# A change to a kernel

A Trainium2 kernel in raw Bass. Each change is traced through the code before it is run; then its result is given, and at the end why.

## The inputs

From the reference program:

~~~python
kernel_name = 'mk_flamingo_gated_d1_seqx_r8_2be15c'
~~~

The reference program's inputs, by name, type and shape:

~~~text
x: float32 [8, 128, 128]
ctx_1024: float32 [8, 128, 128]
g_xattn: float32 [1]
g_ffn: float32 [1]
L0_xattn_Wq: float32 [128, 128]
L0_xattn_bq: float32 [128]
L0_xattn_Wkv: float32 [128, 256]
L0_xattn_bkv: float32 [256]
L0_xattn_Wout: float32 [128, 128]
L0_xattn_bout: float32 [128]
L0_ffn_Wg: float32 [8, 128]
L0_ffn_W1: float32 [8, 512, 128]
L0_ffn_b1: float32 [8, 512]
L0_ffn_Wo: float32 [128, 256]
L0_ffn_bo: float32 [128]
~~~

## The kernel

This version passes the check below. Parts that the changes do not touch are left out, as marked.

~~~python
import concourse.bass as bass
from concourse import mybir
from contextlib import ExitStack
def flamingo_gated_block(nc, x, cT, pack1, wqkv, pack2, w1t, w1s, out):
    fp32, fp32r, u32 = mybir.dt.float32, mybir.dt.float32r, mybir.dt.uint32
    ALU, ACT, AX = mybir.AluOpType, mybir.ActivationFunctionType, mybir.AxisListType
    P, T, D = x.shape
    NH = 16
    HD = D // NH
    HG = 4
    GP = P // HG
    SCALE = float(HD) ** -0.5
    _, NE, H2 = w1t.shape
    HH = H2 // 2
    LN_EPS, TOP_EPS = 1e-5, 1e-9
    PAIRS = NE // 2
    VB = 265
    es = ExitStack()
    with es:
        def sb(name, shape, dt=fp32):
            return es.enter_context(nc.sbuf_tensor(name, shape, dt))
# ... lines 22 to 30 left out
        ident = pk1[:, 0:128]
        bqc, bkc, bvc = pk1[:, 129:130], pk1[:, 130:131], pk1[:, 131:132]
        gates = pk1[:, 132:134]
        wout = pk2[:, 0:128]
# ... lines 35 to 42 left out
        tanh_g = sb("tanh_g", [P, 2])
        wqs = sb("wqs", [D, D])
        bqs = sb("bqs", [D, 1])
        bvl = sb("bvl", [D, P])
        wout_t = sb("wout_t", [D, D])
        woT = sb("woT", [P, 2, D])
        wgc = sb("wgc", [D, NE])
        wg_hi = sb("wg_hi", [D, NE], fp32r)
        wg_lo = sb("wg_lo", [D, NE], fp32r)
# ... lines 52 to 63 left out
        q_stack = sb("q_stack", [P, HG, T, P], fp32r)
        k_stack = sb("k_stack", [P, HG, T, P], fp32r)
# ... lines 66 to 69 left out
        o_sb = sb("o_sb", [P, 2, 2 * P])
# ... lines 71 to 73 left out
        x1 = xs
        stats2 = sb("stats2", [P, T, 6])
        mv2 = sb("mv2", [P, T, 2])
        var2 = sb("var2", [P, T])
# ... lines 78 to 90 stand in the diff
        r2 = sb("r2", [P, RB])
        w2 = sb("w2", [P, RB, 2])
        eq8 = sb("eq8", [P, 2, RB, NE])
        comb = sb("comb", [P, T, NE])
        scomb = sb("scomb", [P, T])
        table = sb("table", [P, 1])
# ... lines 97 to 99 left out
        gl = sb("gl", [P, NE - 1, HH])
        gacc = sb("gacc", [P, 2, HH])
        gsum = sb("gsum", [P, 2, HH])
        gb = sb("gb", [P, HH])
        bo_share = sb("bo_share", [P, RB, D])
        gT = sb("gT", [P, 2, 2, P])
# ... lines 106 to 111 stand in the diff
        out_stored = [sem(f"out_stored{n}") for n in range(2)]
        row_loaded = [sem(f"row_loaded{n}") for n in range(2)]
# ... lines 114 to 116 left out
        pack2_loaded = sem("pack2_loaded")
# ... lines 118 to 130 left out
        pe_xn2_turned = sem("pe_xn2_turned")
        pe_logits = sem("pe_logits")
# ... lines 133 to 135 left out
        act_tanh = sem("act_tanh")
        act_k_ones = sem("act_k_ones")
        act_xT = sem("act_xT")
        act_q_high = sem("act_q_high")
        act_k_high = sem("act_k_high")
        act_v = sem("act_v")
        act_max_row = sem("act_max_row")
        act_probs = sem("act_probs")
        act_values = sem("act_values")
        act_attended = sem("act_attended")
        act_x_high = sem("act_x_high")
        act_logits = sem("act_logits")
        act_router_exp = sem("act_router_exp")
# ... lines 149 to 151 left out
        act_gated = sem("act_gated")
# ... lines 153 to 159 left out
        dve_k_low = sem("dve_k_low")
        dve_out_weights = sem("dve_out_weights")
# ... lines 162 to 164 left out
        dve_maxima = sem("dve_maxima")
        dve_attended = sem("dve_attended")
        dve_x1 = sem("dve_x1")
# ... lines 168 to 173 left out
        dve_result = sem("dve_result")
        pool_constants = sem("pool_constants")
        pool_q_zeroed = sem("pool_q_zeroed")
        pool_v_zeroed = sem("pool_v_zeroed")
# ... lines 178 to 192 left out
        def on(t):
            return 0 <= t < T
# ... lines 195 to 198 left out
        def v_slot(t, half, k):
            cells = v_pad[:, :, :].rearrange("p b c -> p (b c)")
# ... lines 201 to 226 stand in the diff
            sp.dma_start(wproj[:, :], wqkv).then_inc(wqkv_loaded, 16)
            sp.dma_start(pk1[:, :], pack1).then_inc(pack1_loaded, 16)
            sp.dma_start(xs[:, 2:4], x[:, 2:4]).then_inc(x_loaded[1], 16)
            sp.dma_start(xs[:, 4:8], x[:, 4:8]).then_inc(x_loaded[2], 16)
            sp.dma_start(pk2[:, :], pack2).then_inc(pack2_loaded, 16)
# ... lines 232 to 253 left out
            def maxima_stacked(t):
                sp.wait_ge(act_max_row, t + 1)
                sp.dma_start(q_stack[3:128:32, :, t, :].bitcast(fp32),
                             max_row[:, t % 2, :].bitcast(fp32)).then_inc(row_loaded[t % 2], 16)
            w1_in(0)
            keys_stacked(0)
            queries_stacked(0)
            keys_stacked(1)
# ... lines 262 to 269 stand in the diff
                if t < 4:
                    w1_in(t)
            for t in range(T):
                sp.wait_ge(dve_result, t + 1)
# ... lines 274 to 277 left out
        def _(pool):
# ... lines 279 to 319 left out
            def second_norm(t):
                pool.wait_ge(dve_variance2, t + 1)
                nc.gpsimd.tensor_tensor(rstd2[:, t:t + 1], var2[:, t:t + 1], half_pow[:, 0:1],
                                        ALU.pow).then_inc(pool_rstd2, 1)
                pool.wait_ge(pool_rstd2, t + 1)
                if t == 0:
                    pool.wait_ge(pool_constants, 3)
                if t >= 2:
                    pool.wait_ge(pe_xn2_turned, t - 1)
                nc.gpsimd.tensor_scalar(xn2[:, t % 2, 0:D - 1], x1[:, t, 0:D - 1], mv2[:, t, 0:1], rstd2[:, t:t + 1],
                                        ALU.subtract, ALU.mult).then_inc(pool_xn2, 1)
            def expert_added(t, e):
                pool.wait_ge(dve_gated, NE * t + e + 1)
                if e > 1:
# ... lines 334 to 339 stand in the diff
                if b:
                    pool.wait_ge(pool_bias_residual, 2 * b)
                nc.gpsimd.tensor_tensor(bo_share[:, 0:t1 - t0, :], rep(bob_t[:, :], t1 - t0),
                                        bc(scomb[:, t0:t1], D), ALU.mult).then_inc(pool_bias_residual, 1)
# ... lines 344 to 350 stand in the diff
                                            ALU.add).then_inc(pool_residual, 1)
                if on(i - 2):
                    second_norm(i - 2)
                if 0 <= i < NE - 2:
                    w1_centred(i + 2)
# ... lines 356 to 375 stand in the diff
            act.dma_start(cts[:, 0:4], cT[:, 0:4]).then_inc(ctx_loaded[0], 16)
            act.dma_start(cts[:, 4:T], cT[:, 4:T]).then_inc(ctx_loaded[1], 16)
            def keys_high(n):
                t0, t1 = BATCH[n]
                act.wait_ge(pe_k_projected, n + 1)
                nc.scalar.activation(flat(k_hi[:, t0:t1, :]), ps[:, KB[n], 0:(t1 - t0) * P], ACT.Identity,
                                     bias=bkc).then_inc(act_k_high, 1)
            def inputs_turned(n):
                t0, t1 = BATCH[n]
                act.wait_ge(pe_xn_turned, n + 1)
                nc.scalar.copy(flat(xT[:, t0:t1, :]), ps[:, XB, 0:(t1 - t0) * P]).then_inc(act_xT, 1)
            def queries_high(n):
                t0, t1 = BATCH[n]
                act.wait_ge(pe_q_projected, n + 1)
                nc.scalar.activation(flat(q_hi[:, t0:t1, :]), ps[:, QB, 0:(t1 - t0) * P], ACT.Identity,
                                     bias=bqs[:, :]).then_inc(act_q_high, 1)
            def values_in(n):
                t0, t1 = BATCH[n]
                act.wait_ge(pe_v_projected, n + 1)
                nb = 2 * (t1 - t0)
                nc.scalar.copy(v_heads(2 * t0, nb)[:, :, :, 0:HD],
                               ps[:, VPB[n], 0:(t1 - t0) * P].rearrange("p (b k c) -> p b k c", b=nb,
                                                                       c=HD)).then_inc(act_v, 1)
            def exp(t, half):
                act.wait_ge(pe_scores, 2 * t + half + 1)
                if t >= 2:
                    act.wait_ge(pe_values, 2 * (t - 2) + half + 1)
                nc.scalar.activation(probs[:, t % 2, half, :, :], ps[:, SCB:SCB + 2, :], ACT.Exp).then_inc(act_probs, 1)
            def values_out(t):
# ... lines 405 to 417 stand in the diff
                    act.wait_ge(row_loaded[t % 2], 16 * (t // 2))
                nc.scalar.copy(max_row[:, t % 2, :], ps[0:NH, TMB, 0:P]).then_inc(act_max_row, 1)
            def attended_out(t):
                act.wait_ge(pe_attended_turned, t + 1)
                if t >= 2:
                    act.wait_ge(pe_attention_out, t - 1)
# ... lines 424 to 434 stand in the diff
            def sigmoid(n):
                if n >= 3:
                    act.wait_ge(dve_gated, 2 * (n - 2))
                b = pair_bank(n)
                if n < HALF_FORM:
                    act.wait_ge(pe_hidden, n + 1)
                    nc.scalar.activation(sig[:, n % 3, :, :], ps[:, b:b + 2, HH:H2], ACT.Tanh,
                                         scale=0.5).then_inc(act_half_sigmoids, 1)
                    act.wait_ge(act_half_sigmoids, n + 1)
                    nc.scalar.activation(sig[:, n % 3, :, :], sig[:, n % 3, :, :], ACT.Copy, bias=0.5,
                                         scale=0.5).then_inc(act_sigmoids, 1)
                    return
                for k, e in enumerate(((0, 2),) if n < LAST else ((0, 1), (1, 2))):
                    act.wait_ge(pe_hidden, n + 1 + k)
                    nc.scalar.activation(sig[:, n % 3, e[0]:e[1], :], ps[:, b + e[0]:b + e[1], HH:H2],
                                         ACT.Sigmoid).then_inc(act_sigmoids, 1)
            def hidden_out(t):
# ... lines 452 to 458 stand in the diff
                    last = nc.scalar.activation(flat(k_stack[:, g, t0:t1, :]), idle[:, 0:(t1 - t0) * P], ACT.Copy,
                                                bias=1.0)
                last.then_inc(act_k_ones, 1)
# ... lines 462 to 465 left out
            nc.scalar.activation(tanh_g[:, :], gates, ACT.Tanh).then_inc(act_tanh, 1)
# ... lines 467 to 469 left out
            queries_high(0)
            act.wait_ge(dve_v_zeroed, 1)
            keys_high(1)
            values_in(0)
            inputs_turned(1)
# ... lines 475 to 505 stand in the diff
                if on(i - 3):
# ... lines 507 to 521 stand in the diff
        def _(dve):
            chain = [0]
            def link(ins):
                chain[0] += 1
                ins.then_inc(dve_chain, 1)
                dve.wait_ge(dve_chain, chain[0])
            def statistics(n):
                tiles = range(*BATCH[n])
                dve.wait_ge(x_loaded[n], 16)
                for t in tiles:
                    last = nc.vector.bn_stats(stats[:, t, :], xs[:, t, :])
                link(last)
                for t in tiles:
                    last = nc.vector.bn_aggr(mv[:, t, :], stats[:, t, :])
# ... lines 536 to 541 left out
            def keys_low(n):
                t0, t1 = BATCH[n]
                dve.wait_ge(act_k_high, n + 1)
                nc.vector.scalar_tensor_tensor(flat(k_lo[:, t0:t1, :]), ps[:, KB[n], 0:(t1 - t0) * P], bkc,
                                               flat(k_hi[:, t0:t1, :]).bitcast(fp32), ALU.add,
                                               ALU.subtract).then_inc(dve_k_low, 1)
            def queries_low(n):
                t0, t1 = BATCH[n]
                dve.wait_ge(act_q_high, n + 1)
                nc.vector.scalar_tensor_tensor(flat(q_lo[:, t0:t1, :]), ps[:, QB, 0:(t1 - t0) * P], bqs[:, :],
                                               flat(q_hi[:, t0:t1, :]).bitcast(fp32), ALU.add,
# ... lines 553 to 564 stand in the diff
                o = ps[:, ATB, 0:2 * P].rearrange("p (k c) -> p k c", c=GP)[:, :, 0:2 * (HD + 1)].rearrange(
# ... lines 566 to 570 left out
                nc.vector.tensor_tensor(att[:, t % 2, :].rearrange("p (k h c) -> p k h c", h=2, c=HD),
                                        o[:, :, :, 0:HD], rd.unsqueeze(3).to_broadcast([P, NH // 2, 2, HD]),
                                        ALU.mult).then_inc(dve_attended, 1)
            def residual(t):
                dve.wait_ge(pe_attention_out, t + 1)
                if t == 0:
                    dve.wait_ge(pool_residual, 1)
                nc.vector.tensor_tensor(x1[:, t, :], ps[:, ATB, 0:D], x1[:, t, :], ALU.add).then_inc(dve_x1, 1)
                dve.wait_ge(dve_x1, t + 1)
                link(nc.vector.bn_stats(stats2[:, t, :], x1[:, t, :]))
                link(nc.vector.bn_aggr(mv2[:, t, :], stats2[:, t, :]))
                nc.vector.tensor_scalar(var2[:, t:t + 1], mv2[:, t, 1:2], LN_EPS, None,
# ... lines 583 to 589 stand in the diff
                n = t1 - t0
                for k in stages:
                    if k > 0:
                        dve.wait_ge(dve_routed, ROUTE_STAGES * b + k)
                    if k == 0:
                        dve.wait_ge(act_logits, t1)
                        for m in range(n):
                            last = nc.vector.max(top8[:, m, :], lg[:, t0 + m, :])
                    elif k == 1:
                        for m in range(n):
                            nc.vector.max_index(idx8[:, m, :], top8[:, m, :], lg[:, t0 + m, :])
                        last = nc.vector.tensor_tensor(dif8[:, 0:n, :], top8[:, 0:n, :], bc(top8[:, 0:n, 0], 8),
# ... lines 602 to 607 stand in the diff
                    elif k == 3:
                        for c in range(2):
                            nc.vector.tensor_tensor(eq8[:, c, 0:n, :], rep(iota8, n), bc(idxf[:, 0:n, c], NE),
                                                    ALU.is_equal)
                        last = nc.vector.scalar_tensor_tensor(den2[:, 0:n], sum8[:, 0:n], TOP_EPS, s2[:, 0:n],
                                                              ALU.mult, ALU.add)
                    elif k == 4:
                        last = nc.vector.reciprocal(r2[:, 0:n], den2[:, 0:n])
                    elif k == 5:
                        last = nc.vector.tensor_tensor(w2[:, 0:n, :], exp8[:, 0:n, 0:2], bc(r2[:, 0:n], 2), ALU.mult)
                    elif k == 6:
                        nc.vector.tensor_tensor(scomb[:, t0:t1], w2[:, 0:n, 0], w2[:, 0:n, 1], ALU.add)
                        for c in range(2):
                            last = nc.vector.tensor_tensor(eq8[:, c, 0:n, :], eq8[:, c, 0:n, :],
                                                           bc(w2[:, 0:n, c], NE), ALU.mult)
                    else:
                        last = nc.vector.tensor_tensor(comb[:, t0:t1, :], eq8[:, 0, 0:n, :], eq8[:, 1, 0:n, :],
# ... lines 625 to 655 left out
            def experts_sum(t):
                if t >= 2:
                    dve.wait_ge(pe_gated_turned, t - 1)
                if t < T - 1:
                    dve.wait_ge(dve_part_sums, t + 1)
                    dve.wait_ge(pool_experts_added, (NE - 3) * (t + 1))
                    nc.vector.tensor_tensor(gsum[:, t % 2, :], gb[:, :], gacc[:, t % 2, :],
                                            ALU.add).then_inc(dve_gated_sums, 1)
                else:
                    dve.wait_ge(dve_part_sums, T + 1)
                    link(nc.vector.tensor_tensor(gb[:, :], gb[:, :], gl[:, NE - 3, :], ALU.add))
                    dve.wait_ge(dve_gated, NE * T)
                    nc.vector.tensor_tensor(gsum[:, t % 2, :], gb[:, :], gl[:, NE - 2, :],
                                            ALU.add).then_inc(dve_gated_sums, 1)
            def result(t):
                dve.wait_ge(pool_bias_residual, 2 * (route_of(t) + 1))
# ... lines 672 to 678 stand in the diff
            dve.wait_ge(wqkv_loaded, 16)
            nc.vector.tensor_scalar(wqs[:, :], wproj[:, 0:D], SCALE, None, ALU.mult).then_inc(dve_wq_scaled, 1)
# ... lines 681 to 684 left out
            nc.vector.tensor_scalar(bqs[:, :], bqc, SCALE, None, ALU.mult).then_inc(dve_bq_scaled, 1)
            statistics(1)
            keys_low(0)
            dve.wait_ge(dve_bq_scaled, 1)
            queries_low(0)
# ... lines 690 to 715 stand in the diff
                                                   ALU.add).then_inc(dve_bout_scaled, 1)
                if i == 1:
                    nc.vector.tensor_scalar(woT[:, :, :].rearrange("p k d -> p (k d)"), wo_in, tanh_g[:, 1:2], None,
                                            ALU.mult).then_inc(dve_ffn_weights, 1)
                    nc.vector.tensor_scalar(bob_t[:, :], bob, tanh_g[:, 1:2], None,
                                            ALU.mult).then_inc(dve_ffn_weights, 1)
# ... lines 722 to 725 left out
                if i > FIRST_PAIR_SLOT:
                    if pairs_of(i)[0] % PAIRS == 0:
                        experts_sum(pairs_of(i)[0] // PAIRS - 1)
                    gated(pairs_of(i)[0])
                if on(i - 1):
                    attended(i - 1)
# ... lines 732 to 754 stand in the diff
            result(T - 1)
        @block.tensor
        def _(pe):
            mm = nc.tensor.matmul
            def keys(n):
                t0, t1 = BATCH[n]
                if n == 0:
                    pe.wait_ge(wqkv_loaded, 16)
                    pe.wait_ge(ctx_loaded[0], 16)
                if n == 2:
                    pe.wait_ge(ctx_loaded[1], 16)
                    pe.wait_ge(dve_k_low, 1)
                mm(ps[:, KB[n], 0:(t1 - t0) * P], wproj[:, D:2 * D], flat(cts[:, t0:t1, :]), start=True,
                   stop=True).then_inc(pe_k_projected, 1)
# ... lines 769 to 775 stand in the diff
                last.then_inc(pe_v_projected, 1)
            def inputs_turned(n):
                t0, t1 = BATCH[n]
                if n == 0:
                    pe.wait_ge(pack1_loaded, 16)
                    pe.wait_ge(dve_xn, 2)
                else:
                    pe.wait_ge(pool_xn, t1 - 2)
                    pe.wait_ge(act_xT, n)
                for t in range(t0, t1):
                    last = nc.tensor.transpose(ps[:, XB, (t - t0) * P:(t - t0 + 1) * P], xn[:, t, :], ident)
                last.then_inc(pe_xn_turned, 1)
            def queries(n):
                t0, t1 = BATCH[n]
                pe.wait_ge(act_xT, n + 1)
                if n == 0:
                    pe.wait_ge(dve_wq_scaled, 1)
                else:
                    pe.wait_ge(dve_q_low, n)
                mm(ps[:, QB, 0:(t1 - t0) * P], wqs[:, :], flat(xT[:, t0:t1, :]), start=True,
                   stop=True).then_inc(pe_q_projected, 1)
            def max_scores(t, half):
                n = 2 * t + half
                if half == 0:
                    for b in range(3):
# ... lines 801 to 812 stand in the diff
                pe.wait_ge(dve_maxima, 2 * (t + 1))
                if t == 0:
                    pe.wait_ge(dve_k_low, 2)
                else:
                    pe.wait_ge(act_max_row, t)
                nc.tensor.transpose(ps[:, TMB, 0:P], neg_max[:, t % 2, :], ident).then_inc(pe_maxima_turned, 1)
            def scores(t, half):
                n = 2 * t + half
# ... lines 821 to 827 stand in the diff
                    for b in range(2):
                        r = slice(GP * (2 * half + b), GP * (2 * half + b + 1))
                        last = mm(ps[:, SCB + b, P * g:P * (g + 1)], k_stack[r, g, t, :], q_stack[r, g, t, :],
                                  start=True, stop=True)
                last.then_inc(pe_scores, 1)
            def weighted(t, half):
                pe.wait_ge(act_probs, 2 * t + half + 1)
                if half == 0:
                    if t == 0:
                        pe.wait_ge(pool_v_ones, 1)
# ... lines 838 to 845 stand in the diff
                                  probs[:, t % 2, half, gp, P * r:P * (r + 1)], start=(half == 0 and gp == 0),
                                  stop=(half == 1 and gp == 1))
                last.then_inc(pe_values, 1)
            def values_turned(t):
                pe.wait_ge(act_values, t + 1)
                if t == 0:
                    pe.wait_ge(dve_bout_scaled, 1)
                else:
                    pe.wait_ge(dve_x1, t)
                for k in range(2):
                    last = nc.tensor.transpose(ps[:, ATB, P * k:P * (k + 1)], o_sb[:, t % 2, P * k:P * (k + 1)], ident)
                last.then_inc(pe_values_turned, 1)
            def attended_turned(t):
                pe.wait_ge(dve_attended, t + 1)
                nc.tensor.transpose(ps[:, ATB, 0:P], att[:, t % 2, :], ident).then_inc(pe_attended_turned, 1)
            def attention_out(t):
                pe.wait_ge(act_attended, t + 1)
# ... lines 863 to 880 stand in the diff
                    pe.wait_ge(dve_x_low, t + 1)
                if n == 0:
                    pe.wait_ge(dve_maxima, 2 * T)
# ... lines 884 to 890 stand in the diff
                if t == 0:
                    pe.wait_ge(pool_w1_low, 2 * j + 2)
                for e in (2 * j, 2 * j + 1):
                    o = ps[:, pair_bank(n) + e % 2, :]
                    mm(o, x_hi[:, t, :], w_hi[:, e, :], start=True, stop=False)
                    mm(o, x_hi[:, t, :], w_lo[:, e, :], start=False, stop=False)
                    last = mm(o, x_lo[:, t, :], w_hi[:, e, :], start=False, stop=True)
                    if n == LAST and e % 2 == 0:
                        last.then_inc(pe_hidden, 1)
                last.then_inc(pe_hidden, 1)
            def down(t):
# ... lines 902 to 935 stand in the diff
            queries(0)
            keys(1)
# ... lines 938 to 949 stand in the diff
                    weighted(i - 1, 0)
# ... lines 951 to 970 stand in the diff
                    second_norm_turned(i - 3)
                if on(i + 2):
# ... lines 973 to 994 stand in the diff
def kernel(**inputs):
    import numpy as np
# ... lines 997 to 1000 left out
    T, P, D = x.shape
    Wkv, bkv = f["L0_xattn_Wkv"], f["L0_xattn_bkv"]
    W1, b1, Wo, Wg = f["L0_ffn_W1"], f["L0_ffn_b1"], f["L0_ffn_Wo"], f["L0_ffn_Wg"]
    NE, H2, _ = W1.shape
# ... lines 1005 to 1045 left out
~~~

## The check

Each version is built for the chip and then run in the instruction-level simulator with its race detector on. The run must end, and the outputs must be finite and agree with the reference within bounds. A version can fail by a data race, a semaphore race, a deadlock, NaN or inf, wrong values, a read of memory that it has not written, or a refusal by the build. The simulator fills memory that was never written with NaN and refuses most reads of bytes that still belong to an earlier tile. The race detector takes semaphore waits and drains, with what follows from them, as order. Queue order serves between TensorE's matmuls and transposes, except in the row-tile case below; on another engine it does not order a compute instruction's write after an earlier compute instruction's read, whatever the distance. It also counts as data races, when nothing orders them, two engines on one PSUM bank and 32-partition quadrant, reads included; two matmuls from different row tiles of one tiling mode into one bank and quadrant; and two Pool instructions in which different Q7 cores both read or both write the same 16 partitions, the cores being counted from each operand's start partition. A wait on an engine's compute instruction covers its earlier compute instructions. Most reads of SBUF or PSUM bytes last written under another tensor's name are refused, padding included.

## Change 1, to the kernel above

~~~diff
--- before.py
+++ after.py
@@ -78,13 +78,14 @@
         rstd2 = sb("rstd2", [P, T])
         xn2 = sb("xn2", [P, 2, D])
         x_hi, x_lo = q_hi, q_lo
-        RB = 3
+        RB = 4
         lg = sb("lg", [P, T, NE])
         top8 = sb("top8", [P, RB, 8])
         idx8 = sb("idx8", [P, RB, 8], u32)
         idxf = sb("idxf", [P, RB, 2])
         dif8 = sb("dif8", [P, RB, 8])
         exp8 = sb("exp8", [P, RB, 8])
+        neg8 = sb("neg8", [P, RB, 8])
         sum8 = sb("sum8", [P, RB])
         s2 = sb("s2", [P, RB])
         den2 = sb("den2", [P, RB])
@@ -106,6 +107,9 @@
         y = sb("y", [P, 2, D])
         ps = es.enter_context(nc.psum_tensor("ps", [P, 8, 512], fp32))
         MXB, SCB, PVB, ATB, TMB = 0, 2, 4, 5, 6
+        values_at, norm_at, down_at = ps[:, PVB, 0:2 * P], ps[:, PVB, 2 * P:3 * P], ps[:, PVB, 3 * P:4 * P]
+        logits_at = ps[:, PVB, 2 * P:2 * P + NE]
+        turned_at = ps[:, ATB, 2 * P:4 * P]
         x_loaded = [sem(f"x_loaded{n}") for n in range(3)]
         ctx_loaded = [sem(f"ctx_loaded{n}") for n in range(2)]
         w1_loaded = [sem(f"w1_loaded{n}") for n in range(4)]
@@ -201,26 +205,27 @@
             at = t * 2 * VB + 256 * half + GP * k
             return cells[:, at:at + GP]
         BATCH = ((0, 2), (2, 4), (4, 8))
-        KB, VPB, QB, XB = (7, 6, 7), (2, 3, 2), 4, 5
-        FILL = (16, (3, 2), (2, 3), (1, 2))
+        KB, VPB, QB, XB = (7, 6, 7), (2, 3, 5), 4, 5
+        FILL = {"start": 16, "front": 2, "lead": 4, 0: (3, 4), 1: (2, 2), 2: (2, 2), 3: (2, 2), 4: (2, 2)}
         LAST = T * PAIRS - 1
         LAST_ADDED = 3
         FIRST_PAIR_SLOT = 5
-        EARLY = 12
-        HALF_FORM = 14
-        steps = range(-2, T + 3)
-        ROUTED = ((0, 2), (2, 5), (5, 8))
+        LATE = 2 * (T - FIRST_PAIR_SLOT)
+        HALF_FORM = LATE
+        ROUTED = ((0, 2), (2, 4), (4, 8))
         ROUTE_STAGES = 8
-        ROUTE_LAST = {EARLY: range(0, 2), EARLY + 1: (2, 3), EARLY + 2: (4, 5), EARLY + 3: (6, 7)}
+        ROUTE_LAST = {LATE + 7: (0, 1), LATE + 8: (2, 3), LATE + 9: (4, 5, 6, 7)}
         def route_of(t):
             return [b for b, (t0, t1) in enumerate(ROUTED) if t0 <= t < t1][0]
         def pairs_of(i):
             first = 2 * (i - FIRST_PAIR_SLOT)
-            return (first, first + 1) if i >= FIRST_PAIR_SLOT else ()
+            return (first, first + 1) if FIRST_PAIR_SLOT <= i < T else ()
         def pair_bank(n):
-            return (0, 6)[n % 2] if n < 6 else (2, 0, 6)[(n - 6) % 3]
+            return (0, 6)[n % 2] if n < LATE else (2, 0, 6)[(n - LATE) % 3]
         def pair_before(n):
-            return n - 2 if n < 6 else {6: -1, 7: 4, 8: 5}.get(n, n - 3)
+            return n - 2 if n < LATE else {LATE: -1, LATE + 1: LATE - 2, LATE + 2: LATE - 1}.get(n, n - 3)
+        def max_bank(t, half):
+            return SCB if t < 2 and half == 1 else MXB
         @block.sync
         def _(sp):
             sp.dma_start(xs[:, 0:2], x[:, 0:2]).then_inc(x_loaded[0], 16)
@@ -262,8 +267,8 @@
             queries_stacked(1)
             w1_in(1)
             maxima_stacked(0)
+            maxima_stacked(1)
             keys_stacked(2)
-            maxima_stacked(1)
             queries_stacked(2)
             for t in range(2, T):
                 maxima_stacked(t)
@@ -334,6 +339,11 @@
                     pool.wait_ge(pool_experts_added, (NE - 3) * t + e - 1)
                 nc.gpsimd.tensor_tensor(gacc[:, t % 2, :], gacc[:, t % 2, :], gl[:, e - 1, :],
                                         ALU.add).then_inc(pool_experts_added, 1)
+            def pair_added(n):
+                t, j = n // PAIRS, n % PAIRS
+                for e in (2 * j, 2 * j + 1):
+                    if 1 <= e < (NE - 2 if t < T - 1 else LAST_ADDED + 1):
+                        expert_added(t, e)
             def bias_residual(b):
                 t0, t1 = ROUTED[b]
                 pool.wait_ge(dve_routed, ROUTE_STAGES * (b + 1))
@@ -344,7 +354,7 @@
                 pool.wait_ge(pool_bias_residual, 2 * b + 1)
                 nc.gpsimd.tensor_tensor(x1[:, t0:t1, :], x1[:, t0:t1, :], bo_share[:, 0:t1 - t0, :],
                                         ALU.add).then_inc(pool_bias_residual, 1)
-            for i in steps:
+            for i in range(T + 1):
                 if i == 1:
                     pool.wait_ge(dve_bout_scaled, 1)
                     nc.gpsimd.tensor_tensor(x1[:, :, :], xs[:, :, :], rep(bout_t[:, :], T),
@@ -356,20 +366,16 @@
                 for e in {0: (0,), 1: (1,), 2: (2,), 3: (3, 4), 4: (5,), 5: (6,), 6: (7,)}.get(i, ()):
                     w1_low(e)
                 for n in pairs_of(i):
-                    t, j = n // PAIRS, n % PAIRS
-                    for e in (2 * j, 2 * j + 1):
-                        if 1 <= e < NE - 2:
-                            expert_added(t, e)
-                if i == T + 1:
+                    pair_added(n)
+                if i == T - 1:
                     bias_residual(0)
-                if i == T + 2:
+            for n in range(LATE, T * PAIRS):
+                pair_added(n)
+                if n == LATE + 2:
                     bias_residual(1)
-            for n in range(EARLY, T * PAIRS):
-                t, j = n // PAIRS, n % PAIRS
-                for e in (2 * j, 2 * j + 1):
-                    if 1 <= e < (NE - 2 if t < T - 1 else LAST_ADDED + 1):
-                        expert_added(t, e)
-                if n == EARLY + 4:
+                if n == LATE + 3:
+                    second_norm(T - 1)
+                if n == LATE + 11:
                     bias_residual(2)
         @block.scalar
         def _(act):
@@ -405,13 +411,13 @@
                 act.wait_ge(pe_values, 2 * (t + 1))
                 if t >= 2:
                     act.wait_ge(pe_values_turned, t - 1)
-                nc.scalar.copy(o_sb[:, t % 2, :], ps[:, PVB, 0:2 * P]).then_inc(act_values, 1)
+                nc.scalar.copy(o_sb[:, t % 2, :], values_at).then_inc(act_values, 1)
             def x_high(t):
                 if t == 0:
                     for n in range(3):
                         act.wait_ge(q_stacked[n], 48)
                 act.wait_ge(pe_xn2_turned, t + 1)
-                nc.scalar.copy(x_hi[:, t, :], ps[:, PVB, 0:P]).then_inc(act_x_high, 1)
+                nc.scalar.copy(x_hi[:, t, :], norm_at).then_inc(act_x_high, 1)
             def maxima_row(t):
                 act.wait_ge(pe_maxima_turned, t + 1)
                 if t >= 2:
@@ -424,11 +430,16 @@
                 nc.scalar.copy(attT[:, t % 2, :], ps[:, ATB, 0:P]).then_inc(act_attended, 1)
             def logits_out(t):
                 act.wait_ge(pe_logits, t + 1)
-                nc.scalar.copy(lg[:, t, :], ps[:, PVB, 0:NE]).then_inc(act_logits, 1)
+                nc.scalar.copy(lg[:, t, :], logits_at).then_inc(act_logits, 1)
             def router_exp(b):
                 act.wait_ge(dve_routed, ROUTE_STAGES * b + 2)
                 n = ROUTED[b][1] - ROUTED[b][0]
-                nc.scalar.activation(exp8[:, 0:n, :], dif8[:, 0:n, :], ACT.Exp).then_inc(act_router_exp, 1)
+                if b < 2:
+                    nc.scalar.activation(exp8[:, 0:n, :], dif8[:, 0:n, :], ACT.Exp).then_inc(act_router_exp, 1)
+                else:
+                    nc.scalar.activation(exp8[:, 0:n, :], dif8[:, 0:n, :], ACT.Sigmoid)
+                    nc.scalar.activation(neg8[:, 0:n, :], dif8[:, 0:n, :], ACT.Sigmoid,
+                                         scale=-1.0).then_inc(act_router_exp, 1)
             def w1_high(e):
                 act.wait_ge(pool_w1_centred, e + 1)
                 nc.scalar.copy(w_hi[:, e, :], w1[:, e, :]).then_inc(act_w1_high, 1)
@@ -452,7 +463,7 @@
                 act.wait_ge(pe_gated_turned, t + 1)
                 if t >= 2:
                     act.wait_ge(pe_ffn_out, t - 1)
-                nc.scalar.copy(gT[:, t % 2, :, :], ps[:, 4, 0:2 * P]).then_inc(act_gated, 1)
+                nc.scalar.copy(gT[:, t % 2, :, :], turned_at).then_inc(act_gated, 1)
             def keys_ones(n):
                 t0, t1 = BATCH[n]
                 for g in range(HG):
@@ -475,31 +486,29 @@
             queries_high(1)
             values_in(1)
             keys_ones(2)
-            for i in steps:
-                if i == -2:
-                    keys_high(2)
-                    inputs_turned(2)
-                if i == -1:
-                    queries_high(2)
-                    act.wait_ge(pool_v_zeroed, 1)
-                    values_in(2)
-                if on(i):
-                    exp(i, 0)
+            keys_high(2)
+            maxima_row(0)
+            inputs_turned(2)
+            queries_high(2)
+            maxima_row(1)
+            act.wait_ge(pool_v_zeroed, 1)
+            values_in(2)
+            for i in range(T):
+                exp(i, 0)
                 if on(i - 1):
                     values_out(i - 1)
                 if i == FIRST_PAIR_SLOT:
                     router_exp(0)
-                if i == T:
+                if i == T - 1:
                     router_exp(1)
-                if i >= FIRST_PAIR_SLOT:
+                if pairs_of(i):
                     sigmoid(pairs_of(i)[0])
-                if on(i):
-                    exp(i, 1)
+                exp(i, 1)
                 if on(i - 3):
                     x_high(i - 3)
                 if on(i + 2):
                     maxima_row(i + 2)
-                if i >= FIRST_PAIR_SLOT:
+                if pairs_of(i):
                     sigmoid(pairs_of(i)[1])
                 if on(i - 1):
                     attended_out(i - 1)
@@ -507,15 +516,26 @@
                     logits_out(i - 3)
                 for e in {0: (0, 1), 1: (2, 3), 2: (4,), 3: (5,), 4: (6,), 5: (7,)}.get(i, ()):
                     w1_high(e)
-            for n in range(EARLY, T * PAIRS):
+            nc.scalar.activation(table[:, :], tanh_g[:, 0:1], ACT.Sigmoid)
+            values_out(T - 1)
+            for n in range(LATE, T * PAIRS):
                 sigmoid(n)
-                if n == EARLY:
+                if n == LATE:
+                    x_high(T - 3)
+                if n == LATE + 1:
+                    attended_out(T - 1)
+                    logits_out(T - 3)
+                if n == LATE + 2:
+                    x_high(T - 2)
+                if n == LATE + 3:
+                    logits_out(T - 2)
+                if n == LATE + 5:
+                    x_high(T - 1)
+                if n == LATE + 6:
+                    logits_out(T - 1)
+                if n == LATE + 7:
                     router_exp(2)
-                if n == HALF_FORM - 1:
-                    nc.scalar.activation(table[:, :], tanh_g[:, 0:1], ACT.Sigmoid)
-                if n in (EARLY, EARLY + 1):
-                    hidden_out(n - EARLY)
-                elif n > EARLY + 1 and n % PAIRS == 2:
+                if n % PAIRS == 2:
                     hidden_out(n // PAIRS - 1)
             hidden_out(T - 1)
         @block.vector
@@ -553,12 +573,13 @@
                                                ALU.subtract).then_inc(dve_q_low, 1)
             def maxima(t, half):
                 dve.wait_ge(pe_max_scores, 2 * t + half + 1)
+                b = max_bank(t, half)
                 if half == 0 and t >= 2:
                     dve.wait_ge(pe_maxima_turned, t - 1)
                 if half == 0 and t == 0:
                     dve.wait_ge(pool_constants, 3)
                 nc.vector.tensor_reduce(neg_max[:, t % 2, 8 * half:8 * half + 8].rearrange("p (b g) -> p b g", b=2),
-                                        ps[:, MXB:MXB + 2, :].rearrange("p b (g j) -> p b g j", g=HG),
+                                        ps[:, b:b + 2, :].rearrange("p b (g j) -> p b g j", g=HG),
                                         AX.X, ALU.max, negate=True).then_inc(dve_maxima, 1)
             def attended(t):
                 dve.wait_ge(pe_values_turned, t + 1)
@@ -583,7 +604,7 @@
                                         ALU.add).then_inc(dve_variance2, 1)
             def x_low(t):
                 dve.wait_ge(act_x_high, t + 1)
-                nc.vector.tensor_tensor(x_lo[:, t, :], ps[:, PVB, 0:P], x_hi[:, t, :].bitcast(fp32),
+                nc.vector.tensor_tensor(x_lo[:, t, :], norm_at, x_hi[:, t, :].bitcast(fp32),
                                         ALU.subtract).then_inc(dve_x_low, 1)
             def route(b, stages):
                 t0, t1 = ROUTED[b]
@@ -602,6 +623,9 @@
                                                        ALU.subtract)
                     elif k == 2:
                         dve.wait_ge(act_router_exp, b + 1)
+                        if b == 2:
+                            link(nc.vector.reciprocal(neg8[:, 0:n, :], neg8[:, 0:n, :]))
+                            link(nc.vector.tensor_tensor(exp8[:, 0:n, :], exp8[:, 0:n, :], neg8[:, 0:n, :], ALU.mult))
                         nc.vector.tensor_reduce(sum8[:, 0:n], exp8[:, 0:n, :], AX.X, ALU.add)
                         nc.vector.tensor_copy(idxf[:, 0:n, :], idx8[:, 0:n, 0:2])
                         last = nc.vector.tensor_tensor(s2[:, 0:n], exp8[:, 0:n, 0], exp8[:, 0:n, 1], ALU.add)
@@ -672,7 +696,7 @@
                 dve.wait_ge(pe_ffn_out, t + 1)
                 if t >= 2:
                     dve.wait_ge(out_stored[t % 2], 16 * (t // 2))
-                nc.vector.tensor_tensor(y[:, t % 2, :], ps[:, 5, 0:D], x1[:, t, :], ALU.add).then_inc(dve_result, 1)
+                nc.vector.tensor_tensor(y[:, t % 2, :], down_at, x1[:, t, :], ALU.add).then_inc(dve_result, 1)
             nc.vector.memset(idle[:, :], 0.0).then_inc(dve_idle_zeroed, 1)
             nc.vector.memset(v_pad[:, 0:T, :], 0.0).then_inc(dve_v_zeroed, 1)
             statistics(0)
@@ -690,26 +714,25 @@
             statistics(2)
             keys_low(1)
             queries_low(1)
-            for i in steps:
-                if i == -2:
-                    maxima(0, 0)
+            for t in range(2):
+                maxima(t, 0)
+                maxima(t, 1)
+            keys_low(2)
+            maxima(2, 0)
+            queries_low(2)
+            dve.wait_ge(pack2_loaded, 16)
+            dve.wait_ge(act_tanh, 1)
+            nc.vector.tensor_scalar(wout_t[:, :], wout, tanh_g[:, 0:1], None, ALU.mult).then_inc(dve_out_weights, 1)
+            nc.vector.tensor_scalar(bvl[:, :], ident, 0.0, bvc, ALU.mult, ALU.add).then_inc(dve_out_weights, 1)
+            for i in range(T):
                 if on(i - 2):
                     residual(i - 2)
-                if i == -1:
-                    keys_low(2)
                 if i == FIRST_PAIR_SLOT:
                     route(0, range(0, 2))
-                if i == T:
+                if i == T - 1:
                     route(1, range(0, 2))
                 if on(i + 2):
                     maxima(i + 2, 1)
-                if i == -1:
-                    queries_low(2)
-                    dve.wait_ge(pack2_loaded, 16)
-                    dve.wait_ge(act_tanh, 1)
-                    nc.vector.tensor_scalar(wout_t[:, :], wout, tanh_g[:, 0:1], None,
-                                            ALU.mult).then_inc(dve_out_weights, 1)
-                    nc.vector.tensor_scalar(bvl[:, :], ident, 0.0, bvc, ALU.mult, ALU.add).then_inc(dve_out_weights, 1)
                 if i == 0:
                     dve.wait_ge(pe_value_bias, 1)
                     nc.vector.scalar_tensor_tensor(bout_t[:, :], boutb, tanh_g[:, 0:1], ps[:, ATB, 0:D], ALU.mult,
@@ -732,23 +755,30 @@
                 if i == FIRST_PAIR_SLOT:
                     route(0, range(2, ROUTE_STAGES))
                     gated(pairs_of(i)[0])
-                if i == T:
+                if i == T - 1:
                     route(1, range(2, ROUTE_STAGES))
                 if on(i + 3):
                     maxima(i + 3, 0)
                 if on(i - 3):
                     x_low(i - 3)
-                if i >= FIRST_PAIR_SLOT:
+                if pairs_of(i):
                     gated(pairs_of(i)[1])
-            for n in range(EARLY, T * PAIRS):
+            residual(T - 2)
+            for n in range(LATE, T * PAIRS):
                 gated(n)
+                if n % PAIRS == 0:
+                    experts_sum(n // PAIRS - 1)
+                if n == LATE:
+                    attended(T - 1)
+                    x_low(T - 3)
+                if n == LATE + 2:
+                    residual(T - 1)
+                    x_low(T - 2)
+                if n == LATE + 5:
+                    x_low(T - 1)
                 if n in ROUTE_LAST:
                     route(2, ROUTE_LAST[n])
-                if n % PAIRS == 0:
-                    experts_sum(n // PAIRS - 1)
-                if n in (EARLY + 1, EARLY + 2):
-                    result(n - EARLY - 1)
-                elif n % PAIRS == PAIRS - 1 and EARLY + 2 < n < LAST:
+                if n % PAIRS == PAIRS - 1 and n < LAST:
                     result(n // PAIRS - 1)
             experts_sum(T - 1)
             result(T - 2)
@@ -769,7 +799,7 @@
             def values(n):
                 t0, t1 = BATCH[n]
                 if n == 2:
-                    pe.wait_ge(act_v, 1)
+                    pe.wait_ge(act_xT, 3)
                 for t in range(t0, t1):
                     last = mm(ps[:, VPB[n], (t - t0) * P:(t - t0 + 1) * P], cts[:, t, :], wproj[:, 2 * D:3 * D],
                               start=True, stop=True)
@@ -801,12 +831,15 @@
                         if t == BATCH[b][0]:
                             pe.wait_ge(k_stacked[b], 48)
                             pe.wait_ge(q_stacked[b], 48)
-                if n >= 1:
-                    pe.wait_ge(dve_maxima, n)
+                if n == 1:
+                    pe.wait_ge(act_v, 2)
+                elif n >= 2:
+                    pe.wait_ge(dve_maxima, n - 1 if n < 5 else n)
+                o = max_bank(t, half)
                 for g in range(HG):
                     for b in range(2):
                         r = slice(GP * (2 * half + b), GP * (2 * half + b + 1))
-                        last = mm(ps[:, MXB + b, P * g:P * (g + 1)], q_stack[r, g, t, :], k_stack[r, g, t, :],
+                        last = mm(ps[:, o + b, P * g:P * (g + 1)], q_stack[r, g, t, :], k_stack[r, g, t, :],
                                   start=True, stop=True)
                 last.then_inc(pe_max_scores, 1)
             def maxima_turned(t):
@@ -821,7 +854,7 @@
                 if n >= 1:
                     pe.wait_ge(act_probs, n)
                 else:
-                    pe.wait_ge(act_v, 3)
+                    pe.wait_ge(dve_maxima, 4)
                 if half == 0:
                     pe.wait_ge(row_loaded[t % 2], 16 * (t // 2 + 1))
                 for g in range(HG):
@@ -838,8 +871,6 @@
                         pe.wait_ge(dve_q_low, 3)
                     else:
                         pe.wait_ge(act_values, t)
-                    if t >= 3:
-                        pe.wait_ge(act_logits, t - 2)
                 for gp in range(2):
                     for r in range(HG):
                         last = mm(ps[GP * r:GP * (r + 1), PVB, P * gp:P * (gp + 1)], v_slot(t, half, HG * gp + r),
@@ -863,18 +894,17 @@
                 mm(ps[:, ATB, 0:D], attT[:, t % 2, :], wout_t[:, :], start=True,
                    stop=True).then_inc(pe_attention_out, 1)
             def second_norm_turned(t):
-                pe.wait_ge(act_values, min(t + 3, T))
                 if t >= 1:
                     pe.wait_ge(act_logits, t)
                 pe.wait_ge(pool_xn2, t + 1)
-                nc.tensor.transpose(ps[:, PVB, 0:P], xn2[:, t % 2, :], ident).then_inc(pe_xn2_turned, 1)
+                nc.tensor.transpose(norm_at, xn2[:, t % 2, :], ident).then_inc(pe_xn2_turned, 1)
             def logits(t):
                 pe.wait_ge(dve_x_low, t + 1)
                 if t == 0:
                     pe.wait_ge(dve_ffn_weights, 3)
-                mm(ps[:, PVB, 0:NE], x_hi[:, t, :], wg_hi[:, :], start=True, stop=False)
-                mm(ps[:, PVB, 0:NE], x_hi[:, t, :], wg_lo[:, :], start=False, stop=False)
-                mm(ps[:, PVB, 0:NE], x_lo[:, t, :], wg_hi[:, :], start=False, stop=True).then_inc(pe_logits, 1)
+                mm(logits_at, x_hi[:, t, :], wg_hi[:, :], start=True, stop=False)
+                mm(logits_at, x_hi[:, t, :], wg_lo[:, :], start=False, stop=False)
+                mm(logits_at, x_lo[:, t, :], wg_hi[:, :], start=False, stop=True).then_inc(pe_logits, 1)
             def experts(n):
                 t, j = n // PAIRS, n % PAIRS
                 if j == 0:
@@ -884,7 +914,7 @@
                 if n == 1:
                     pe.wait_ge(act_max_row, T)
                     pe.wait_ge(dve_k_low, 3)
-                if n == 6:
+                if n == LATE:
                     pe.wait_ge(act_probs, 2 * T)
                 if pair_before(n) >= 0:
                     pe.wait_ge(dve_gated, 2 * (pair_before(n) + 1))
@@ -902,34 +932,21 @@
                 pe.wait_ge(act_gated, t + 1)
                 if t >= 1:
                     pe.wait_ge(dve_result, t)
-                else:
-                    pe.wait_ge(dve_x1, T)
                 for k in range(2):
-                    last = mm(ps[:, 5, 0:D], gT[:, t % 2, k, :], woT[:, k, :], start=(k == 0), stop=(k == 1))
+                    last = mm(down_at, gT[:, t % 2, k, :], woT[:, k, :], start=(k == 0), stop=(k == 1))
                 last.then_inc(pe_ffn_out, 1)
             def turn(t):
                 pe.wait_ge(dve_gated_sums, t + 1)
-                if t == 0:
-                    pe.wait_ge(act_logits, T)
-                else:
+                if t >= 1:
                     pe.wait_ge(act_gated, t)
                 for k in range(2):
-                    last = nc.tensor.transpose(ps[:, 4, P * k:P * (k + 1)], gsum[:, t % 2, P * k:P * (k + 1)], ident)
+                    last = nc.tensor.transpose(turned_at[:, P * k:P * (k + 1)], gsum[:, t % 2, P * k:P * (k + 1)], ident)
                 last.then_inc(pe_gated_turned, 1)
             def keep_busy(n, bank):
                 for _ in range(n):
                     mm(ps[:, bank, :], idle[:, 0:P], idle[:, :], start=True, stop=True)
-            def keep_busy_in_slot(i, place):
-                if i < 0:
-                    if i == -2 and place == 0:
-                        pe.wait_ge(act_v, 2)
-                    keep_busy(FILL[1][place], 3)
-                elif i < FIRST_PAIR_SLOT:
-                    if i == 0 and place == 0:
-                        pe.wait_ge(dve_k_low, 3)
-                    keep_busy(FILL[2 if i < 2 else 3][place], 7)
             pe.wait_ge(dve_idle_zeroed, 1)
-            keep_busy(FILL[0], XB)
+            keep_busy(FILL["start"], XB)
             keys(0)
             inputs_turned(0)
             values(0)
@@ -938,12 +955,22 @@
             values(1)
             inputs_turned(1)
             queries(1)
-            for i in steps:
-                if i == -2:
-                    keys(2)
-                    max_scores(0, 0)
-                if on(i):
-                    scores(i, 0)
+            max_scores(0, 0)
+            max_scores(0, 1)
+            keys(2)
+            pe.wait_ge(act_xT, 2)
+            keep_busy(FILL["front"], XB)
+            max_scores(1, 0)
+            inputs_turned(2)
+            max_scores(1, 1)
+            maxima_turned(0)
+            queries(2)
+            max_scores(2, 0)
+            values(2)
+            maxima_turned(1)
+            keep_busy(FILL["lead"], SCB)
+            for i in range(T):
+                scores(i, 0)
                 if on(i - 2):
                     attention_out(i - 2)
                 if on(i - 1):
@@ -951,20 +978,17 @@
                     weighted(i - 1, 1)
                 if i == 0:
                     pe.wait_ge(dve_out_weights, 2)
-                    pe.wait_ge(act_xT, 3)
+                    pe.wait_ge(act_v, 3)
                     mm(ps[:, ATB, 0:D], bvl[:, :], wout_t[:, :], start=True, stop=True).then_inc(pe_value_bias, 1)
                 if on(i + 2):
                     max_scores(i + 2, 1)
-                if i >= FIRST_PAIR_SLOT:
+                if pairs_of(i):
                     experts(pairs_of(i)[0])
-                if i == -2:
-                    inputs_turned(2)
-                if i == -1:
-                    queries(2)
-                    values(2)
-                keep_busy_in_slot(i, 0)
-                if on(i):
-                    scores(i, 1)
+                else:
+                    if i == 0:
+                        pe.wait_ge(dve_k_low, 3)
+                    keep_busy(FILL[i][0], KB[2])
+                scores(i, 1)
                 if on(i - 1):
                     values_turned(i - 1)
                 if on(i - 3):
@@ -973,22 +997,37 @@
                     maxima_turned(i + 2)
                 if on(i + 3):
                     max_scores(i + 3, 0)
-                if i >= FIRST_PAIR_SLOT:
+                if pairs_of(i):
                     experts(pairs_of(i)[1])
-                keep_busy_in_slot(i, 1)
+                else:
+                    keep_busy(FILL[i][1], KB[2])
                 if on(i - 1):
                     attended_turned(i - 1)
                 if on(i - 3):
                     logits(i - 3)
-            for n in range(EARLY, T * PAIRS):
+            attention_out(T - 2)
+            weighted(T - 1, 0)
+            weighted(T - 1, 1)
+            for n in range(LATE, T * PAIRS):
                 experts(n)
-                if n in (EARLY, EARLY + 1):
-                    turn(n - EARLY)
-                elif n > EARLY + 1 and n % PAIRS == 2:
+                if n == LATE:
+                    values_turned(T - 1)
+                    second_norm_turned(T - 3)
+                if n == LATE + 1:
+                    attended_turned(T - 1)
+                    logits(T - 3)
+                if n == LATE + 2:
+                    attention_out(T - 1)
+                    second_norm_turned(T - 2)
+                if n == LATE + 3:
+                    logits(T - 2)
+                if n == LATE + 5:
+                    second_norm_turned(T - 1)
+                if n == LATE + 6:
+                    logits(T - 1)
+                if n % PAIRS == 2:
                     turn(n // PAIRS - 1)
-                if n in (EARLY + 1, EARLY + 2):
-                    down(n - EARLY - 1)
-                elif n > EARLY + 2 and n % PAIRS == 3:
+                if n % PAIRS == 3:
                     down(n // PAIRS - 1)
             turn(T - 1)
             down(T - 1)
~~~

### Trace

1. Diff in order.
- `RB` 3→4, new `neg8`. Views: `values_at` bank 4 cols 0:256, `norm_at` bank 4 256:384, `down_at` bank 4 384:512, `logits_at` bank 4 from 256, `turned_at` bank 5 256:512.
- `VPB` (2,3,5), new `FILL`, `LATE` = 2*(8-5) = 6, `HALF_FORM` 6, `ROUTED` (0,2),(2,4),(4,8), `ROUTE_LAST` at 13, 14, 15, `pairs_of` ends at T, `pair_bank`/`pair_before` switch at 6, `max_bank` gives bank 2 for t<2, half 1.
- SP: `maxima_stacked(1)` ahead of `keys_stacked(2)`.
- Pool: `pair_added`; loop to T; `bias_residual` and `second_norm(T - 1)` moved.
- ACT: bank-4 reads renamed; sigmoid form in `router_exp(2)`; `hidden_out` reads bank 5; front unrolled; tail reordered.
- DVE: `maxima` bank; `x_low` reads `norm_at`; quotient in `route(2)`; `result` reads `down_at`; order changed.
- PE: `values(2)` waits `act_xT` 3; `max_scores` waits changed; `scores(0,0)` waits `dve_maxima` 4; `weighted` loses `act_logits`; `second_norm_turned` loses `act_values`; `down` loses `dve_x1`; `turn` loses `act_logits`; fills and tail reordered.

2. Front banks. `max_scores(0,1)` writes banks 2,3, which ACT `values_in(0)` and `values_in(1)` read; `pe.wait_ge(act_v, 2)` orders that. n=2 (bank 0) waits `dve_maxima` 1; n=3 (bank 2) waits 2; n=4 (bank 0) waits 3; n=5 (bank 0) waits 5. These counts match the DVE order (0,0),(0,1),(1,0),(1,1),(2,0).

3. Does the filler strike a bank being read? The front fill in bank 5 follows `act_xT` 2. `values(2)` in bank 5 waits `act_xT` 3. The lead fill in bank 2 follows `maxima_turned(1)`, which waits `dve_maxima` 4. The value-bias matmul in bank 5 waits `act_v` 3. Bank 7 fill waits `dve_k_low` 3. The front is ordered.

4. `neg8` is written by the second ACT sigmoid before DVE reads it; the semaphore on that activation covers the earlier one into `exp8`. sigmoid(x)/sigmoid(-x) = e^x, so the values hold. DVE steps are linked. At RB=4 the batch (4,8) fits.

5. `second_norm_turned` lost `act_values` min(t+3, T). Slot 3: PE runs `values_turned(2)`, which waits `act_values` 3, and then writes `norm_at` for t=0. ACT's `values_out(2)` read of bank 4 is therefore finished. In the tail `values_turned(7)` waits `act_values` 8 before `second_norm_turned(5)`. The removed wait is implied.

6. `weighted` lost `if t >= 3: pe.wait_ge(act_logits, t - 2)`. Who else touches bank 4 around `weighted(3, 0)`? Disjoint columns do not help: the hazard is per bank and quadrant, reads included, and the Trainium skill's PSUM page says to guard by bank × quadrant rather than by address.
PE, slot 3 end: `attended_turned(2)`, `logits(0)` (writes bank 4, `pe_logits` = 1). Slot 4: `scores(4,0)`, `attention_out(2)`, `weighted(3,0)` writing bank 4, all four quadrants through r = 0..3.
ACT, slot 3: `exp(3,0)`, `values_out(2)`, `exp(3,1)`, `x_high(0)`, `maxima_row(5)`, `attended_out(2)`, `logits_out(0)`, which waits `pe_logits` 1 and reads `logits_at` in bank 4.

7. Is there an implied order from `logits_out(0)` to `weighted(3,0)`? PE waits after `logits(0)`:
- `scores(4,0)`: `act_probs` 8, posted by `exp(3,1)`, earlier than `logits_out(0)` on ACT; `row_loaded[0]` 48, from `maxima_row(4)`, ACT slot 2.
- `attention_out(2)`: `act_attended` 3, posted by `attended_out(2)`, the ACT instruction just before `logits_out(0)`.
- `weighted(3,0)`: `act_probs` 7 from `exp(3,0)`; `act_values` 3 from `values_out(2)`. Both earlier.
A wait covers earlier ACT instructions, never a later one. DVE offers none: DVE waits on `act_logits` only in `route`, at slot 5. So the ACT read and the PE write on bank 4 are unordered. The same holds for t = 4, 5, 6: `weighted(t,0)` against `logits_out(t-3)`.

8. Does `x_high(0)`/`x_low(0)` against `weighted(3)` also fail? `logits(0)` waits `dve_x_low` 1, which follows `x_high(0)`, so those are closed; only the logits read is open.

9. Tail, bank 5. At n=6 PE issues `values_turned(7)` and then `turn(0)`, whose wait is `dve_gated_sums` 1. DVE posts that from `experts_sum(0)` in slot 7, since `pairs_of(7)[0]` = 4. `attended(7)` comes later on DVE, after `gated(6)`, and reads bank 5. `turn(0)` has no wait covering that read, so this is a second cross-engine overlap in one bank, met later.

10. Could a deadlock come before slot 4? Front chains: `maxima(2,0)` needs `max_scores(2,0)`, after `queries(2)`, which needs `act_xT` 3 and `dve_q_low` 2; ACT runs `maxima_row(0)` before `inputs_turned(2)` and PE turns inputs before maxima 0, with no cycle: `maxima_turned(0)` needs `dve_maxima` 2 only. `max_scores(1,1)` does not wait on ACT's later work. The run reaches slot 4.

11. Weighing: the riskiest access is the PE write of bank 4 in `weighted(3,0)`, and no semaphore path from `logits_out(0)` reaches it. The detector goes by such paths, so the finding does not depend on timing. The bank 5 overlap of `turn(0)` comes after it. Forecast: a data race, as a PSUM bank conflict between TensorE and ScalarE on bank 4.

Verdict before the run: it fails with a data race (chance of passing: 4 in 100).

### Result

The version failed with a data race.

~~~text
PsumBankConflict: PSUM bank conflict (core 0): Activation READ(ps) and the earlier PE WRITE(ps) both use PSUM bank 4, partitions 0-31, and nothing orders them: the earlier instruction is PE instruction #315 and engine Activation is only synchronized with PE instructions through #301.
Prior Instruction I-1676 :  PE Matmult out=[dt.float32@ps_set+2176:[[4096, 32], [1, 128]]] in=[dt.float32@probs_set+2560:[[4096, 128], [1, 128]], dt.float32@v_pad_set+1718:[[4240, 128], [1, 32]]] start_tensor_calc=False stop_tensor_calc=False tile_size=(128, 32) tile_position=(0, 0) 
Current Instruction I-468 : ACT TensorCopy wait:S[pe_logits]>=1 out=[dt.float32@lg_set:[[64, 128], [1, 8]]] in=[dt.float32@ps_set+2304:[[4096, 128], [1, 8]]]  update:S[act_logits]++1
~~~

## Trying a fix

Steps 6 and 7 found it: I-468 is `logits_out(0)`, and PE #315 is a `weighted(3, 0)` matmul, unordered in bank 4. Its `act_logits` wait must return. The tail's `turn(0)`, `attended_turned(7)`, `down(0)`, `down(1)`, `second_norm_turned(6)` and `logits(7)` lack waits likewise.

~~~diff
--- before.py
+++ after.py
@@ -872,4 +872,6 @@
                     else:
                         pe.wait_ge(act_values, t)
+                    if t >= 3:
+                        pe.wait_ge(act_logits, t - 2)
                 for gp in range(2):
                     for r in range(HG):
@@ -888,4 +890,6 @@
                 last.then_inc(pe_values_turned, 1)
             def attended_turned(t):
+                if t == T - 1:
+                    pe.wait_ge(act_gated, 1)
                 pe.wait_ge(dve_attended, t + 1)
                 nc.tensor.transpose(ps[:, ATB, 0:P], att[:, t % 2, :], ident).then_inc(pe_attended_turned, 1)
@@ -897,7 +901,11 @@
                 if t >= 1:
                     pe.wait_ge(act_logits, t)
+                if t == T - 2:
+                    pe.wait_ge(dve_result, 1)
                 pe.wait_ge(pool_xn2, t + 1)
                 nc.tensor.transpose(norm_at, xn2[:, t % 2, :], ident).then_inc(pe_xn2_turned, 1)
             def logits(t):
+                if t == T - 1:
+                    pe.wait_ge(dve_result, 2)
                 pe.wait_ge(dve_x_low, t + 1)
                 if t == 0:
@@ -933,4 +941,8 @@
                 if t >= 1:
                     pe.wait_ge(dve_result, t)
+                if t == 0:
+                    pe.wait_ge(act_logits, T - 2)
+                if t == 1:
+                    pe.wait_ge(dve_x_low, T)
                 for k in range(2):
                     last = mm(down_at, gT[:, t % 2, k, :], woT[:, k, :], start=(k == 0), stop=(k == 1))
@@ -938,4 +950,6 @@
             def turn(t):
                 pe.wait_ge(dve_gated_sums, t + 1)
+                if t == 0:
+                    pe.wait_ge(dve_attended, T)
                 if t >= 1:
                     pe.wait_ge(act_gated, t)
~~~

`weighted` now follows the logits read three tiles back. In the tail, each PE write to bank 4 or 5 follows the last read there by the other engines: `attended(7)`, `hidden_out(0)`, `logits_out(5)`, `result(0)`, `x_low(7)` and `result(1)`. Every awaited count depends only on PE work issued earlier, so no deadlock is expected. The main remaining risk is a buffer reuse in left-out lines, such as those of `gated`, under the new order. Chance of passing: 77 in 100.

The patched version passed the check.

The pass confirms that the waits together order every bank access in the checked run without deadlock; it was not run on a chip. The patch cures the fault: it puts back in `weighted` the wait that the change dropped, and adds waits in the tail. No run tested the `weighted` hunk or the tail hunks alone. The forecast speaks of PE work alone; `result(0)`, which posts `dve_result` 1, also waits for `pool_bias_residual` 2, a count that Pool posts.

## Why change 1 failed

Separate columns do not help: the rule, in the check and in the Trainium skill's PSUM page, goes by bank and 32-partition quadrant, reads included. Before the change, `pe.wait_ge(act_logits, t - 2)` protected `weighted`, and `turn(0)` and `down(0)` kept their own waits.

A chip is exposed too: the skill page measures a PE write overlapping a ScalarE read in one bank and quadrant as `PSUM_COLLISION`, the colliding reads mostly returning wrong data. Whether the two accesses here overlap in time on a chip was not tested.

The trace in hindsight. Steps 6 and 7 decided it. One remark in step 10 is false: `maxima_turned(0)` does not need `dve_maxima` 2 only, since it also waits for `dve_k_low` 2. DVE posts that in `keys_low(1)`, ahead of its maxima, so the finding of no cycle stands. Step 7's list, "t = 4, 5, 6", is incomplete: `weighted(7,0)` against `logits_out(4)` is equally open by the code, since `act_attended` 7 precedes that read. Its remark that DVE waits on `act_logits` only at slot 5 is also too short: `route(1)` waits on it in slot 7 and `route(2)` in the tail. No wait of PE ahead of these writes covers the `logits_out(t-3)` read by way of those either, so the finding stands. The failing run settles only the bank 4 pair it names.

Step 9's second fault, `turn(0)` beside the read in `attended(7)`, stands by the code, but no run showed it alone. The trace missed its like in the tail: `attended_turned(7)` against `hidden_out(0)` in bank 5, and in bank 4 `down(0)` against `logits_out(5)`, `second_norm_turned(6)` against `result(0)`, `down(1)` against `x_high(7)` and `x_low(7)`, and `logits(7)` against `result(1)`. The patched version orders all of them.

To carry over. When PSUM results are given separate columns of one bank and the waits between their users are dropped, check every pair of engines by bank and quadrant. For each access, confirm that a chain of waits or drains leads from that instruction itself or a later compute instruction of its engine, and not only from the one just ahead of it, to the next access there by another engine.
